# A change to a kernel

A Trainium2 kernel in raw Bass. Each change is traced through the code before it is run; then its result is given, and at the end why.

## The inputs

From the reference program:

~~~python
kernel_name = 'mk_decoder_postln_d2_seqx_r8_d99d10'
~~~

The reference program's inputs, by name, type and shape:

~~~text
x: float32 [64, 128, 128]
ctx_1024: float32 [64, 77, 128]
fside_BxSxS2_0: float32 [64, 128, 77]
mask_BxSxS2_ik1: int32 [64, 128, 77]
L0_attn_fw_Win: float32 [128, 512]
L0_attn_fw_convw: float32 [256, 4]
L0_attn_fw_convb: float32 [256]
L0_attn_fw_Wx: float32 [256, 40]
L0_attn_fw_Wdt: float32 [8, 256]
L0_attn_fw_bdt: float32 [256]
L0_attn_fw_Alog: float32 [256, 16]
L0_attn_fw_D: float32 [256]
L0_attn_fw_Wout: float32 [256, 128]
L0_attn_bw_Win: float32 [128, 512]
L0_attn_bw_convw: float32 [256, 4]
L0_attn_bw_convb: float32 [256]
L0_attn_bw_Wx: float32 [256, 40]
L0_attn_bw_Wdt: float32 [8, 256]
L0_attn_bw_bdt: float32 [256]
L0_attn_bw_Alog: float32 [256, 16]
L0_attn_bw_D: float32 [256]
L0_attn_bw_Wout: float32 [256, 128]
L0_attn_fwn_w: float32 [128]
L0_attn_fwn_b: float32 [128]
L0_attn_fin_w: float32 [128]
L0_attn_fin_b: float32 [128]
L0_attn_ff_W1: float32 [128, 256]
L0_attn_ff_b1: float32 [256]
L0_attn_ff_W2: float32 [256, 128]
L0_attn_ff_b2: float32 [128]
L0_xattn_wq_k: float32 [128, 128]
L0_xattn_wq_b: float32 [128]
L0_xattn_wk_k: float32 [128, 128]
L0_xattn_wk_b: float32 [128]
L0_xattn_wv_k: float32 [128, 128]
L0_xattn_wv_b: float32 [128]
L0_xattn_wo_k: float32 [128, 128]
L0_xattn_wo_b: float32 [128]
L0_ffn_ln1_g: float32 [128]
L0_ffn_ln1_b: float32 [128]
L0_ffn_ln2_g: float32 [128]
L0_ffn_ln2_b: float32 [128]
L0_ffn_wq: float32 [128, 128]
L0_ffn_bq: float32 [128]
L0_ffn_wk: float32 [128, 128]
L0_ffn_bk: float32 [128]
L0_ffn_wv: float32 [128, 128]
L0_ffn_bv: float32 [128]
L0_ffn_wo: float32 [128, 128]
L0_ffn_bo: float32 [128]
L0_ffn_gate_w: float32 [128, 8]
L0_ffn_gate_b: float32 [8]
L0_ffn_w1: float32 [8, 128, 512]
L0_ffn_b1: float32 [8, 512]
L0_ffn_w2: float32 [8, 512, 128]
L0_ffn_b2: float32 [8, 128]
L1_attn_Wq: float32 [128, 128]
L1_attn_Wk: float32 [128, 128]
L1_attn_Wv: float32 [128, 128]
L1_attn_Wo: float32 [128, 128]
L1_attn_qn_w: float32 [8]
L1_attn_kn_w: float32 [8]
L1_xattn_wq_w: float32 [128, 128]
L1_xattn_wq_b: float32 [128]
L1_xattn_wk_w: float32 [128, 128]
L1_xattn_wk_b: float32 [128]
L1_xattn_wv_w: float32 [128, 128]
L1_xattn_wv_b: float32 [128]
L1_xattn_wo_w: float32 [128, 128]
L1_xattn_wo_b: float32 [128]
L1_ffn_clip_x: float32 [1]
L1_ffn_clip_down: float32 [1]
L1_ffn_w_gate: float32 [352, 128]
L1_ffn_w_up: float32 [352, 128]
L1_ffn_w_down: float32 [128, 352]
~~~

## The kernel

This version passes the check below. Parts that the changes do not touch are left out, as marked.

~~~python
from contextlib import ExitStack
import numpy as np
import concourse.bass as bass
from concourse import mybir
F32 = mybir.dt.float32
BF16 = mybir.dt.bfloat16
I32 = mybir.dt.int32
ALU = mybir.AluOpType
ACT = mybir.ActivationFunctionType
AX = mybir.AxisListType
P = 128
B, S, D = 64, 128, 128
S2 = 77
H, DH = 16, 8
GB = 4
NG = B // GB
GT = GB * S
EPS = 1e-5
MASK = (125.0, 61.0 * 2 ** 17, 9.0 * 2 ** 9)
class Count:
    def __init__(self, sem, per):
        self.sem, self.per = sem, per
    def at(self, t, j=0):
        v = t * self.per + j
        return max(v, 0) if isinstance(v, int) else v
class Chain:
    def __init__(self, sem):
        self.sem, self.base, self.n = sem, 0, 0
    def start(self, base):
        self.base, self.n = base, 0
    def next(self):
        self.n += 1
        return self.base + self.n
def looped(eng, sem, turns, per, prologue, body, tail):
    chain = Chain(sem)
    prologue(eng, chain)
    base = chain.n
    chain.start(base)
    body(eng, chain, 0)
    base += chain.n
    with eng.Fori(1, turns - 1) as i:
        chain.start((i - 1) * per + base)
        body(eng, chain, i)
    assert chain.n == per, chain.n
    base += (turns - 2) * per
    chain.start(base)
    body(eng, chain, turns - 1)
    chain.start(base + chain.n)
    tail(eng, chain)
def attention(nc, const, banks, tag, x_in, x_out, wq, wk, wv, wo, scale, bq=None, bk=None, bv=None, bo=None,
              ctx=None, mask=None, gate=None, ln=None, rms=None, normed=True):
    sk = S if ctx is None else S2
    kt = GB * sk
    PARTS = 3
    K_TIMES = (3, 2, 1)
    Q_ROWS = (0, 8 * DH, 10 * DH)
    K_ROWS = ((0, 0, 3), (8 * DH, 3, 6))
    FILLS = len(Q_ROWS) + len(K_ROWS)
    T_AT = 2
    VC, VT = 16, 32
    VW = H // 2 * VC
    TURNS = NG // 2
# ... lines 63 to 75 stand in the diff
    uses = sorted(slot, key=lambda u: slot[u])
    NU = len(uses)
    nu = {u: n for n, u in enumerate(uses)}
    Q, K = ("qn", "kn") if rms else ("q", "k")
    part_slot = (slot[Q], slot[K])
    LOADS = 1 + (ctx is not None) + (mask is not None)
    def due(z, now, i, l, last):
        g = 2 * i + l + (1 if z >= 0 else 2)
        return now == z % 16 and not (last and g >= NG), g, (1 - l if z >= 0 else l)
    with ExitStack() as st:
        def sb(name, shape, dt=F32):
            return st.enter_context(nc.sbuf_tensor(f"{tag}_{name}", shape, dt))
        def sem(name, per=1):
            return Count(nc.alloc_semaphore(f"{tag}_{name}"), per)
        dram_q = nc.dram_tensor(f"{tag}_q_parts", (2, PARTS, P, GT), BF16, kind="Internal").ap()
        dram_k = nc.dram_tensor(f"{tag}_k_parts", (2, sum(K_TIMES), P, kt), BF16, kind="Internal").ap()
        w = sb("w", [P, 4, D])
        bqk = sb("bqk", [P, 2])
        bvb = sb("bvb", [P, D])
        bob = sb("bob", [P, D])
        lnw = sb("lnw", [P, 2, D])
        xp = sb("xp", [P, 2, GB, D])
        xr = sb("xr", [P, 2, GB, D])
        cx = sb("cx", [P, GB, D]) if ctx is not None else None
        mi = sb("mi", [P, GB, S2], I32) if mask is not None else None
        hidden = sb("hidden", [P, 2, GB, S2], BF16) if mask is not None else None
        hide = sb("hide", [P, 2, P], BF16) if mask is not None else None
        gp = sb("gp", [P, 2, GB, S2]) if gate is not None else None
        xn = sb("xn", [P, GB, D]) if ln is not None else None
        xT = sb("xT", [P, GT])
        cT = sb("cT", [P, kt]) if ctx is not None else xT
        qf = sb("qf", [P, 2, GT])
        qr = sb("qr", [P, 2, GT])
        qp = sb("qp", [P, 2, PARTS, GT], BF16)
        qtok = sb("qtok", [P, 2, GB, D]) if rms else None
        sq = sb("sq", [P, 2, GB * D]) if rms else None
        ms = sb("ms", [P, 3, 2, GB * H]) if rms else None
        eps = sb("eps", [P, 1]) if rms else None
        Qs = sb("Qs", [P, 2, H, GT], BF16)
        Ks = sb("Ks", [P, 2, H, kt], BF16)
        vS = sb("vS", [P, 2, GB, D])
        vB = sb("vB", [P, 2, H, VT])
        sm = sb("sm", [P, 2, H, S2]) if mask is not None else None
        den = sb("den", [P, 8, H]) if gate is not None else None
        nm = sb("nm", [P, 2, 3, H])
        nmp = sb("nmp", [P, 2, PARTS, H], BF16)
        nmT = sb("nmT", [P, 2, S], BF16)
        pT = sb("pT", [P, 2, H, S])
        ou = sb("ou", [P, 2, S])
        rden = sb("rden", [P, H])
        on = sb("on", [P, D])
        oT = sb("oT", [P, S])
        r = sb("r", [P, 2, D])
        stat = sb("stat", [P, 2, 8])
        var = sb("var", [P, 2, 2])
        lst = sb("lst", [P, GB, 8]) if ln is not None else None
        lvar = sb("lvar", [P, 2, GB]) if ln is not None else None
        s_w = sem("weights"); s_setup = sem("setup"); s_zero = sem("zeroed"); s_zero1 = sem("second_stacks_zeroed"); s_xp = sem("x_loaded"); s_xr = [sem(f"residual_loaded{l}", 16) for l in range(2)]
        s_xpfree = sem("x_used"); s_pb = sem("proj_written", NU); s_pf = sem("proj_evacuated", NU)
        s_hi = sem("hi_ready", 2); s_r1 = sem("rest1_ready", 2)
        s_mid = sem("mid_ready", 2); s_lo = sem("lo_ready", 2)
        s_ps = sem("parts_stored", 16 * (PARTS + 1)); s_stk = [sem(f"stack_loaded{l}", 16 * FILLS) for l in range(2)]
        s_ln = sem("front_var", 1); s_lp = sem("front_pow", 1); s_xn = sem("front_norm", 1); s_xs = sem("front_centred"); s_xm = sem("front_scaled")
        s_neg = sem("neg_ready"); s_sq = sem("squares", 2); s_ms = sem("sums_of_squares", 2); s_rt = sem("roots"); s_qn = sem("qk_normed", 2); s_inv = sem("root_inverses")
        s_S = sem("scores", 4); s_Sf = sem("scores_used", 4); s_nmp = sem("max_parts"); s_T = sem("max_transposed")
        s_nmT = sem("max_rows"); s_st = sem("shifted", 4); s_e = sem("exp", 4)
        s_gp = [sem(f"gate_loaded{l}", 16) for l in range(2)]; s_tw = sem("weights_turned", 4); s_ev = sem("weights_copied", 4)
        s_mx = sem("row_maxima", 4) if mask is not None else None
        s_pg = sem("gated", 4); s_vb = sem("values_spread"); s_pv = sem("pv", 4); s_ou = sem("pv_evacuated")
        s_ot = sem("out_turned"); s_on = sem("out_normed"); s_o2 = sem("out_turned_back"); s_oT = sem("oT")
        s_y = sem("y"); s_r = sem("residual"); s_v = sem("var"); s_pw = sem("pow"); s_xo = sem("x_done") if normed else s_r
        s_xb = sem("residual_biased"); s_store = sem("stored"); s_bq = sem("q_bias_scaled"); s_dve = nc.alloc_semaphore(f"{tag}_dve_done")
        s_pool = nc.alloc_semaphore(f"{tag}_pool_chain")
        s_step = nc.alloc_semaphore(f"{tag}_passed")
        s_use = s_st if gate is None else s_S
        s_read = s_Sf if gate is None else s_e
        bankS, bankT, bankO, bankP, bankM, bankY = banks[0:2], banks[2:4], banks[4], banks[5], banks[6], banks[7]
        bankMb = bankM.bitcast(BF16)
        NZ = 2 + (gate is None) + (sk < P)
        zeros = half_pow[:, 0:1].unsqueeze(1).to_broadcast([P, H, GT // 2])
# ... lines 156 to 159 left out
        def columns(t, half, u, lo, n):
            c = 2 * half + u
# ... lines 162 to 167 left out
        def _(sp):
# ... lines 169 to 199 left out
            def save_parts(g, par):
# ... lines 201 to 206 left out
                for part, times in enumerate(K_TIMES):
                    save(dram_k[par, at:at + times], qp[:, 1, part:part + 1, 0:kt].to_broadcast([P, times, kt]))
# ... lines 209 to 252 left out
            turn(TURNS - 1, last=True)
            for l in range(2):
                store(NG - 2 + l, l)
            sp.wait_ge(s_store.sem, NG * 16)
        @block.tensor
        def _(pe):
            def use(g, u):
                pe.wait_ge(s_pf.sem, s_pf.at(g, nu[u]))
            def done(ins):
                ins.then_inc(s_pb.sem, 1)
            def prep(u, g, par):
                use(g, u)
                if u == "x":
                    if ln is not None:
                        pe.wait_ge(s_xn.sem, s_xn.at(g + 1))
                    else:
                        pe.wait_ge(s_xp.sem, (g + 1) * 16 * LOADS)
                    for b in range(GB):
                        src = xn[:, b, :] if ln is not None else xp[:, par, b, :]
                        ins = pe.transpose(bankP[:, b * S:(b + 1) * S], src, ident[:])
                if u == "c":
                    for b in range(GB):
                        ins = pe.transpose(bankP[:, b * S2:(b + 1) * S2], cx[0:S2, b, :], ident[0:S2, 0:S2])
                if u == "q":
                    ins = pe.matmul(bankP[:], w[:, 0, :], xT[:], start=True, stop=True)
                if u == "k":
                    ins = pe.matmul(bankP[:, 0:kt], w[:, 1, :], cT[:], start=True, stop=True)
                if u in ("qt", "kt"):
                    for b in range(GB):
                        ins = pe.matmul(bankP[:, b * S:(b + 1) * S], xT[:, b * S:(b + 1) * S], w[:, 0 if u == "qt" else 1, :],
                                        start=True, stop=True)
                if u in ("qn", "kn"):
                    t = 0 if u == "qn" else 1
                    pe.wait_ge(s_qn.sem, s_qn.at(g, t + 1))
                    for b in range(GB):
                        ins = pe.transpose(bankP[:, b * S:(b + 1) * S], qtok[:, t, b, :], ident[:])
                if u == "v":
                    for b in range(GB):
                        ins = pe.matmul(bankP[0:sk, b * D:(b + 1) * D], cT[:, b * sk:(b + 1) * sk], w[:, 2, :],
                                        start=True, stop=True)
                done(ins)
            def scores(i, lb, c):
                b, l, q = 8 * i + lb, lb // GB, lb % GB
                if c == 0 and q == 0:
                    pe.wait_ge(s_stk[l].sem, s_stk[l].at(i + 1))
                    if mask is not None:
                        pe.wait_ge(s_neg.sem, s_neg.at(2 * i + l + 1))
                pe.wait_ge(s_read.sem, s_read.at(b, c + 1 - 2))
                if mask is not None:
                    o = bankS[c % 2][:, 0:4 * sk].rearrange("p (h k) -> p h k", h=4)
                    for part in range(2):
                        pe.matmul(o, hide[:, part, :], hidden[:, l, q, :].unsqueeze(1).to_broadcast([P, 4, S2]),
                                  start=(part == 0), stop=False)
                for h in range(4):
                    hh = 4 * c + h
                    ins = pe.matmul(bankS[c % 2][:, h * sk:(h + 1) * sk], Qs[:, l, hh, q * S:(q + 1) * S],
                                    Ks[:, l, hh, q * sk:(q + 1) * sk], start=(mask is None), stop=(mask is None or h == 3))
                ins.then_inc(s_S.sem, 1)
            def turn_max(b, lb):
                pe.wait_ge(s_nmp.sem, s_nmp.at(b + 1))
                pe.wait_ge(s_r.sem, s_r.at(b - 3))
                pe.sem_inc(s_step, 1)
                pe.transpose(bankMb[0:PARTS * H, 0:S], nmp[:, lb % 2].rearrange("p a h -> p (a h)"),
                             identb[:]).then_inc(s_T.sem, 1)
            def shifted(b, lb, c):
                l, q = lb // GB, lb % GB
                pe.wait_ge(s_nmT.sem, s_nmT.at(b + 1))
                pe.wait_ge(s_e.sem, s_e.at(b, c + 1 - 2))
                for h in range(4):
                    hh = 4 * c + h
                    o = bankT[c % 2][0:sk, h * S:(h + 1) * S]
                    pe.matmul(o, Ks[:, l, hh, q * sk:(q + 1) * sk], Qs[:, l, hh, q * S:(q + 1) * S],
                              start=True, stop=False)
                    ins = pe.matmul(o, sel[:, hh, 0:sk], nmT[:, lb % 2, :], start=False, stop=True)
                ins.then_inc(s_st.sem, 1)
            def turn_weights(b, lb, c):
                pe.wait_ge(s_pg.sem, s_pg.at(b, c + 1))
                pe.wait_ge(s_ev.sem, s_ev.at(b, c + 1 - 2))
                for h in range(4):
                    ins = pe.transpose(bankT[c % 2][0:sk, h * S:(h + 1) * S], sm[:, lb % 2, 4 * c + h, :], ident[:])
# ... lines 333 to 347 stand in the diff
                pe.wait_ge(s_ou.sem, s_ou.at(b + 1))
                pe.wait_ge(s_oT.sem, s_oT.at(b))
                pe.sem_inc(s_step, 1)
                for half in range(2):
                    ins = pe.transpose(bankY[:, half * VW:(half + 1) * VW], ou[:, half, :], ident[:])
                ins.then_inc(s_ot.sem, 1)
            def turn_back(b):
                pe.wait_ge(s_on.sem, s_on.at(b + 1))
                pe.transpose(bankY[:, 0:S], on[:], ident[:]).then_inc(s_o2.sem, 1)
            def out(b):
                pe.wait_ge(s_oT.sem, s_oT.at(b + 1))
                pe.wait_ge(s_r.sem, s_r.at(b))
                if gate is None:
                    pe.wait_ge(s_nmT.sem, s_nmT.at(min(b + 4, B) if isinstance(b, int) else b + 4))
                pe.matmul(bankM[:, 0:D], oT[:], w[:, 3, :], start=True, stop=True).then_inc(s_y.sem, 1)
            def step(i, lb, c, live):
                b = 8 * i + lb
                if live(0):
                    scores(i, lb, c)
                if gate is not None:
                    if live(1):
                        turn_weights(b - 1, (lb - 1) % 8, c)
                else:
                    if c == max_at and live(1):
                        turn_max(b - 1, (lb - 1) % 8)
                    k, chunk = turned_chunk(c)
                    if live(k):
                        shifted(b - k, (lb - k) % 8, chunk)
                if live(2):
                    values(b - 2, (lb - 2) % 8, c)
                if c == 1 and live(3):
                    turn_out(b - 3)
                if c == out_at and live(4):
                    out(b - 4)
                if c == 3 and live(3):
                    turn_back(b - 3)
            def slots(i, lb, c, last):
                for u in uses:
                    now, g, par = due(slot[u], 4 * (lb % GB) + c, i, lb // GB, last)
                    if now:
                        prep(u, g, par)
            def turn(i, first=False, last=False):
                for lb in range(8):
                    for c in range(4):
                        step(i, lb, c, lambda k: not (first and lb < k))
                        slots(i, lb, c, last)
            for g in range(2):
                for u in uses:
                    if g == 0 or slot[u] < 0:
                        prep(u, g, g)
                    if g == 0 and u == "x":
                        pe.wait_ge(s_w.sem, 16 * NW)
            pe.wait_ge(s_zero.sem, NZ)
            if mask is not None:
                pe.wait_ge(s_setup.sem, 1)
            turn(0, first=True)
            with pe.Fori(1, TURNS - 1) as i:
                turn(i)
            turn(TURNS - 1, last=True)
            for k in range(TAIL):
                for c in range(4):
                    step(TURNS, k, c, lambda n: k < n)
        @block.scalar
        def _(act):
            def clear_queries(par, zeroed):
                act.activation(Qs[:, par].bitcast(F32), zeros, ACT.Copy, scale=0.0).then_inc(zeroed, 1)
            def scale_bias():
                act.wait_ge(s_w.sem, 16 * NW)
                if rms or bq is not None:
                    act.activation(bqk[:, 0:1], bqk[:, 0:1], ACT.Copy, scale=scale).then_inc(s_bq.sem, 1)
                    act.wait_ge(s_bq.sem, 1)
            def evac(g, u, dst, src, **k):
                act.wait_ge(s_pb.sem, s_pb.at(g, nu[u] + 1))
                act.activation(dst, src, ACT.Identity, **k).then_inc(s_pf.sem, 1)
            def prep(u, g, par):
                if u == "x":
                    evac(g, "x", xT[:], bankP[:])
                if u == "c":
                    evac(g, "c", cT[:], bankP[:, 0:kt])
                if u in ("qt", "kt"):
                    t = 0 if u == "qt" else 1
                    act.wait_ge(s_pb.sem, s_pb.at(g, nu[u] + 1))
                    act.wait_ge(s_ms.sem, s_ms.at(g - 1, t + 1))
                    act.activation(sq[:, t, :], bankP[:], ACT.Square).then_inc(s_sq.sem, 1)
                    act.wait_ge(s_pf.sem, s_pf.at(g - 1, nu["qn" if t == 0 else "kn"] + 1))
                    evac(g, u, qtok[:, t].rearrange("p b d -> p (b d)"), bankP[:])
                if u in ("q", "k", "qn", "kn"):
                    t = 0 if u[0] == "q" else 1
                    n, bias = ((GT, bq), (kt, bk))[t]
                    act.wait_ge(s_lo.sem, s_lo.at(g - 1, t + 1))
                    k = {"scale": scale} if t == 0 else {}
                    if rms:
                        k = {"scale": bqk[:, t:t + 1]}
                    elif bias is not None:
                        k["bias"] = bqk[:, t:t + 1]
                    evac(g, u, qf[:, t, 0:n], bankP[:, 0:n], **k)
            def root(g):
                act.wait_ge(s_ms.sem, s_ms.at(g + 1))
                act.wait_ge(s_qn.sem, s_qn.at(g))
                act.activation(ms[:, 1], ms[:, 0], ACT.Sqrt, scale=1.0 / DH, bias=eps[:]).then_inc(s_rt.sem, 1)
            def exp(b, lm, c):
                p = lm % 2
                act.wait_ge(s_pv.sem, s_pv.at(b - 2, c + 1))
                act.wait_ge(s_st.sem, s_st.at(b, c + 1))
                src = bankT[c % 2][0:sk, :]
                act.activation(pT[0:sk, p, 4 * c:4 * c + 4, :].rearrange("p h t -> p (h t)"), src, ACT.Exp).then_inc(s_e.sem, 1)
            def exp_rows(b, lm, c):
                act.wait_ge(s_mx.sem, s_mx.at(b, c + 1))
                act.sem_inc(s_step, 1)
                if c == 0:
                    act.wait_ge(s_tw.sem, s_tw.at(b - 1))
                    act.sem_inc(s_step, 1)
                for h in range(4 * c, 4 * c + 4):
                    ins = act.activation(sm[:, lm % 2, h, :], bankS[c % 2][:, (h - 4 * c) * S2:(h - 4 * c + 1) * S2], ACT.Exp, bias=nm[:, lm % 2, 0, h:h + 1],
                                         accum_out=den[:, lm, h:h + 1])
                ins.then_inc(s_e.sem, 1)
            def step(i, lb, c, live):
                b = 8 * i + lb
# ... lines 466 to 472 stand in the diff
                    if c > 0 and live(0):
                        exp_rows(b, lb, c - 1)
                else:
                    k, chunk = turned_chunk(c)
                    if live(k):
                        exp(b - k, (lb - k) % 8, chunk)
                if c == 0 and live(4):
                    act.wait_ge(s_o2.sem, s_o2.at(b - 4 + 1))
                    act.wait_ge(s_y.sem, s_y.at(b - 4))
                    act.activation(oT[:], bankY[:, 0:S], ACT.Copy).then_inc(s_oT.sem, 1)
            def slots(i, lb, c, last):
                for u in uses:
                    now, g, par = due(slot[u], 4 * (lb % GB) + c, i, lb // GB, last)
                    if u != "v" and now:
                        prep(u, g, par)
                if rms:
                    now, g, par = due(root_at, 4 * (lb % GB) + c, i, lb // GB, last)
                    if now:
                        root(g)
            def turn(i, first=False, last=False):
                for lb in range(8):
                    for c in range(4):
                        step(i, lb, c, lambda k: not (first and lb < k))
                        slots(i, lb, c, last)
            clear_queries(0, s_zero.sem)
            for g in range(2):
                for u in uses:
                    if rms and u == "qn":
                        if g == 0:
                            act.wait_ge(s_setup.sem, 1)
                        root(g)
                    if u != "v" and (g == 0 or slot[u] < 0):
                        prep(u, g, g)
                    if g == 0 and u == "x":
                        scale_bias()
                if g == 0:
                    clear_queries(1, s_zero1.sem)
            turn(0, first=True)
            with act.Fori(1, TURNS - 1) as i:
                turn(i)
            turn(TURNS - 1, last=True)
            for k in range(TAIL):
                for c in range(4):
                    step(TURNS, k, c, lambda n: k < n)
        @block.vector
        def _(dve):
            dve.memset(Ks[:, 0], 0.0).then_inc(s_zero.sem, 1)
            def front_stats(v, ch, g, par):
                v.wait_ge(s_xp.sem, (g + 1) * 16 * LOADS)
                v.wait_ge(s_xn.sem, s_xn.at(g))
                for b in range(GB):
                    ins = v.bn_stats(lst[:, b, 0:6], xp[:, par, b, :])
                ins.then_inc(ch.sem, 1)
                v.wait_ge(ch.sem, ch.next())
                v.sem_inc(s_step, 1)
                for b in range(GB):
                    ins = v.bn_aggr(lst[:, b, 6:8], lst[:, b, 0:6])
                ins.then_inc(ch.sem, 1)
                v.wait_ge(ch.sem, ch.next())
                v.wait_ge(s_lp.sem, s_lp.at(g))
                v.tensor_scalar(lvar[:, 0, :], lst[:, :, 7], EPS, None, ALU.add).then_inc(s_ln.sem, 1)
            def front_norm(v, ch, g, par):
                v.wait_ge(s_lp.sem, s_lp.at(g + 1))
                v.wait_ge(s_pf.sem, s_pf.at(g - 1, nu["x"] + 1))
                for b in range(GB):
                    ins = v.tensor_scalar(xn[:, b, :], xp[:, par, b, :], lst[:, b, 6:7], lvar[:, 1, b:b + 1],
                                          ALU.subtract, ALU.mult)
                ins.then_inc(s_xs.sem, 1)
            def front_scale(v, ch, g, par):
                v.wait_ge(s_xs.sem, s_xs.at(g + 1))
                v.sem_inc(s_xpfree.sem, 1)
                v.tensor_tensor(xn[:], xn[:], lnw[:, 0, :].unsqueeze(1).to_broadcast([P, GB, D]), ALU.mult).then_inc(s_xm.sem, 1)
            def front_shift(v, ch, g, par):
                v.wait_ge(s_xm.sem, s_xm.at(g + 1))
                v.tensor_tensor(xn[:], xn[:], lnw[:, 1, :].unsqueeze(1).to_broadcast([P, GB, D]), ALU.add).then_inc(s_xn.sem, 1)
            def masks(v, ch, g, par):
                v.wait_ge(s_xp.sem, (g + 1) * 16 * LOADS)
                v.wait_ge(s_S.sem, s_S.at((g - 1) * GB))
                v.tensor_scalar(hidden[:, par], mi[:], 1.0, -MASK[0], ALU.subtract, ALU.mult).then_inc(s_neg.sem, 1)
            def squares(v, ch, g, t):
# ... lines 553 to 560 left out
            def rms_norm(v, ch, g, t):
                v.wait_ge(s_inv.sem, s_inv.at(g + 1))
                v.wait_ge(s_pf.sem, s_pf.at(g, nu["qt" if t == 0 else "kt"] + 1))
                q4 = qtok[:, t].rearrange("p b (d h) -> p b d h", d=DH)
                v.tensor_tensor(q4, q4, ms[:, 2, t, :].rearrange("p (b h) -> p b h", h=H).unsqueeze(2).to_broadcast([P, GB, DH, H]), ALU.mult).then_inc(s_qn.sem, 1)
            def high(v, ch, g, t):
                n = (GT, kt)[t]
# ... lines 568 to 570 left out
            def middle(v, ch, g, t):
                n = (GT, kt)[t]
# ... lines 573 to 583 left out
            work = [(slot["v"] + later["v"], value_rows), (part_slot[0] + later["high"], lambda v, ch, g, par: high(v, ch, g, 0)),
                    (part_slot[1] + later["high"], lambda v, ch, g, par: high(v, ch, g, 1)),
                    (part_slot[0] + later["middle"], lambda v, ch, g, par: middle(v, ch, g, 0)),
                    (part_slot[1] + later["middle"], lambda v, ch, g, par: middle(v, ch, g, 1))]
            if ln is not None:
                work += list(zip(norm_at, (front_stats, front_norm, front_scale, front_shift)))
# ... lines 590 to 616 left out
            def maxima_rows(v, ch, b, lm):
                v.wait_ge(s_T.sem, s_T.at(b + 1))
                v.wait_ge(s_st.sem, s_st.at(b - 1))
                v.tensor_copy(nmT[0:PARTS * H, lm % 2, :], bankMb[0:PARTS * H, 0:S]).then_inc(s_nmT.sem, 1)
# ... lines 621 to 708 left out
        def _(pool):
            ins = pool.memset(vB[:], 0.0)
# ... lines 711 to 713 left out
            if gate is None:
                for p in range(2):
                    for half in range(2):
                        for u in range(2):
                            pool.memset(columns(vB[:, p], half, u, DH, 1), 1.0).then_inc(s_pool, 1)
# ... lines 719 to 743 left out
            def rest1(g, t):
                n = (GT, kt)[t]
# ... lines 746 to 748 left out
            def low(g, t):
                n = (GT, kt)[t]
# ... lines 751 to 755 left out
            work = [(norm_at[0] if ln is not None else 2 if mask is not None else slot[turned] + 1, front),
                    (part_slot[0] + later["high"], lambda g: rest1(g, 0)), (part_slot[1] + later["high"], lambda g: rest1(g, 1)),
                    (part_slot[0] + later["middle"], lambda g: low(g, 0)), (part_slot[1] + later["middle"], lambda g: low(g, 1))]
            work.sort(key=lambda z: z[0])
            def spread(i, b, lm):
# ... lines 761 to 767 left out
                for half in range(2):
                    for u in range(2):
                        ins = pool.tensor_copy(columns(vB[0:sk, p], half, u, 0, DH), src[:, half, u])
# ... lines 771 to 815 left out
def experts(nc, const, banks, x, x1, y, a):
# ... lines 817 to 820 left out
    TILES = B * S // P
# ... lines 822 to 828 left out
    with ExitStack() as st:
        def sb(name, shape, dt=F32):
            return st.enter_context(nc.sbuf_tensor(f"moe_{name}", shape, dt))
        def sem(name, per=1):
            return Count(nc.alloc_semaphore(f"moe_{name}"), per)
        rows_in = nc.dram_tensor("moe_rows_in", (SORTED * P, DN), F32, kind="Internal").ap()
        results = nc.dram_tensor("moe_results", (B * S + SORTED * P, D), F32, kind="Internal").ap()
# ... lines 836 to 893 left out
        results_g = results[0:B * S].rearrange("(g b t) d -> g t b d", b=GB, t=S)
# ... lines 895 to 958 left out
        def _(pe):
            pe.wait_ge(s_set.sem, 1)
            pe.wait_ge(s_wf.sem, 16 * NWF)
            def front(g, l):
# ... lines 963 to 966 left out
                for b in range(GB):
                    ins = pe.transpose(banks[l][:, b * S:(b + 1) * S], hs[:, l, b, 0:D], ident[:])
                ins.then_inc(s_tp.sem, 1)
            def logits(g, l):
                pe.wait_ge(s_hT.sem, s_hT.at(g + 1))
                pe.sem_inc(s_step, 1)
                for b in range(GB):
                    ins = pe.matmul(all_logits[:, g, b, :], hT[:, l, b * S:(b + 1) * S], gws[:], start=True, stop=True)
# ... lines 975 to 1041 left out
        def _(act):
# ... lines 1043 to 1075 left out
            def w2_copied(q, j):
# ... lines 1077 to 1080 left out
                act.activation(w2e[:, j].rearrange("p c d -> p (c d)"), w2s[:, e].rearrange("p c d -> p (c d)"), ACT.Copy).then_inc(s_w2.sem, 1)
# ... lines 1082 to 1254 left out
        def _(pool):
# ... lines 1256 to 1270 left out
            then(pool.iota(spare[:].rearrange("p q b -> p (q b)"), [[P, SORTED]], base=B * S + 1, channel_multiplier=1, allow_small_or_imprecise_dtypes=True))
# ... lines 1272 to 1322 left out
def mamba(nc, const, banks, x, y, a):
# ... lines 1324 to 1389 left out
    with ExitStack() as st:
        def sb(name, shape, dt=F32):
            return st.enter_context(nc.sbuf_tensor(f"m_{name}", shape, dt))
        def sem(name, per=1):
# ... lines 1394 to 1413 left out
        xTp = sb("xTp", [P, GB, PADS + S])
# ... lines 1415 to 1535 left out
        def _(pe):
# ... lines 1537 to 1539 left out
            def piece(at, what, n, g, l, d):
# ... lines 1541 to 1548 left out
                if name == "xT":
                    pe.wait_ge(s_x.sem, s_x.at(g + 1))
                    pe.sem_inc(s_step, 1)
                    for b in range(GB):
                        ins = pe.matmul(o[:, b * S:(b + 1) * S], xg[:, l, b, :], turned_by[d][:], start=True, stop=True)
                if name in ("c0", "c1"):
                    if part == 0:
                        pe.wait_ge(s_pf[6].sem, s_pf[6].at(at("xT")[1] + 1))
                    ins = pe.matmul(o, wck[:, d, part, c * P:(c + 1) * P], xTp[:, :, part:part + S], start=(part == 0),
# ... lines 1558 to 1568 left out
                if name == "o":
                    if part == 0:
                        ins = pe.matmul(o, turned_by[d][:], xg[:, l].rearrange("p b d -> p (b d)"), start=True, stop=False)
                    else:
                        pe.wait_ge(s_yz.sem, s_yz.at(n + 1))
                        for b in (2 * part - 2, 2 * part - 1):
                            for c in range(NC):
                                ins = pe.matmul(o[:, b * D:(b + 1) * D], yd[:, c, b * S:(b + 1) * S], wo[:, d, c, :], start=False,
                                                stop=(b == GB - 1 and c == NC - 1))
                    end = part == 2
                if name == "yT":
# ... lines 1580 to 1582 left out
                    for b in (2 * part, 2 * part + 1):
                        pe.matmul(o[:, b * S:(b + 1) * S], nrm[:, 0, b, :], ident[:], start=True, stop=False)
                        ins = pe.matmul(o[:, b * S:(b + 1) * S], nrm[:, 1, b, :], flip[:], start=False, stop=True)
# ... lines 1586 to 1589 left out
                if name == "f":
                    if part == 0:
                        pe.wait_ge(s_md.sem, s_md.at(g + 1))
                    for b in (2 * part, 2 * part + 1):
                        for c in range(NC):
                            pe.matmul(o[:, b * D:(b + 1) * D], md[:, c, b * S:(b + 1) * S], w2[:, c, :], start=(c == 0), stop=False)
                        ins = pe.matmul(o[:, b * D:(b + 1) * D], yTb[:, b * S:(b + 1) * S], ident[:], start=False, stop=True)
# ... lines 1597 to 1644 left out
        def _(act):
# ... lines 1646 to 1648 left out
            act.activation(cb[:], cb[:], ACT.Copy, scale=0.5).then_inc(s_act, 1)
            act.activation(wo[:], wo[:], ACT.Copy, scale=0.5).then_inc(s_act, 1)
            act.activation(nw[:, 1:2], nw[:, 1:2], ACT.Copy, scale=2.0).then_inc(s_act, 1)
# ... lines 1652 to 1658 left out
            def prep(at, n, d, what):
# ... lines 1660 to 1663 left out
                if what == "xT":
                    o, free = src("xT")
                    act.activation(xTp[:, :, PADS:], o.rearrange("p (b t) -> p b t", b=GB), ACT.Copy).then_inc(free, 1)
# ... lines 1667 to 1677 left out
                if what == "xd":
# ... lines 1679 to 1682 left out
                    act.activation(xd[:], o[0:XM, :], ACT.Copy)
                    act.activation(ch_hi[CROW:, :], o[CROW:CROW + NS, :], ACT.Copy).then_inc(s_hi.sem, 1)
                    act.activation(Cs[0:NS, d, :], o[CROW:CROW + NS, :], ACT.Copy).then_inc(free, 1)
                    act.wait_ge(s_pf[7].sem, s_pf[7].at(at("xd")[1] + 1))
                    act.sem_inc(s_xd.sem, 1)
                if what == "move":
                    act.wait_ge(s_rest.sem, s_rest.at(n + 1))
                    act.activation(ch_mid[CROW:, :], ch_r[CROW:, :], ACT.Copy).then_inc(s_mid.sem, 1)
                    act.activation(Cs[32:32 + NS, d, :], ch_r[CROW:, :], ACT.Copy).then_inc(s_Csh.sem, 1)
# ... lines 1692 to 1708 left out
            def output(at, g, d):
# ... lines 1710 to 1712 left out
                act.activation(nrm[:, d].rearrange("p b d -> p (b d)"), banks[k], ACT.Copy).then_inc(s_pf[k].sem, 1)
# ... lines 1714 to 1718 left out
            def forward(at, g, l, what):
# ... lines 1720 to 1732 left out
                elif what == "f":
                    act.wait_ge(s_o.sem, s_o.at(g))
                    act.activation(ff[:].rearrange("p b d -> p (b d)"), banks[k], ACT.Copy).then_inc(s_pf[k].sem, 1)
# ... lines 1736 to 1897 left out
        def _(pool):
# ... lines 1899 to 1917 left out
            def prep(n, d, what):
# ... lines 1919 to 1924 left out
                if what == "far":
                    pool.wait_ge(s_dtu.sem, s_dtu.at(n + 1))
                    pool.sem_inc(s_step, 1)
                    pool.memset(dt[:, d].rearrange("p c (b t) -> p (c b) t", t=S)[:, :, 0:1], FAR).then_inc(s_dt.sem, 1)
# ... lines 1929 to 1970 left out
def quantized(nc, const, banks, x, y, a):
    I = 352
    IC = 3
# ... lines 1974 to 1979 left out
    with ExitStack() as st:
        def sb(name, shape, dt=F32):
            return st.enter_context(nc.sbuf_tensor(f"q_{name}", shape, dt))
        def sem(name, per=1):
# ... lines 1984 to 2002 left out
        kt = sb("kt", [P, IC])
# ... lines 2004 to 2057 left out
        def _(pe):
# ... lines 2059 to 2075 left out
            def turned(g):
# ... lines 2077 to 2079 left out
                for b in range(GB):
                    ins = pe.transpose(bankAb[:, b * S:(b + 1) * S], xqb[:, b * S:(b + 1) * S], identb[:])
# ... lines 2082 to 2101 left out
            def down(g, par):
# ... lines 2103 to 2105 left out
                for b in range(GB):
                    for c in range(IC):
                        n = P if c < 2 else IL
                        ins = pe.matmul(banks[2 + par][:, b * D:(b + 1) * D], hq[0:n, par, c, b * S:(b + 1) * S], wdT[0:n, c, :],
# ... lines 2110 to 2117 left out
        def _(act):
# ... lines 2119 to 2121 left out
            act.activation(wT[:].rearrange("p c d -> p (c d)"), bankAb[:, 0:2 * IC * P], ACT.Copy).then_inc(s_wT.sem, 1)
            act.wait_ge(s_wt.sem, s_wt.at(0, 2))
            act.activation(wdT[:, 0:2, :].rearrange("p c d -> p (c d)"), bankAb[:, 0:2 * D], ACT.Copy)
            act.activation(wdT[0:IL, 2, :], bankAb[0:IL, 2 * D:3 * D], ACT.Copy).then_inc(s_wT.sem, 1)
            act.wait_ge(s_k.sem, s_k.at(1))
            def copied(g, par):
                act.wait_ge(s_xt.sem, s_xt.at(g + 1))
                act.wait_ge(s_gu.sem, s_gu.at(g - 1))
                act.activation(xT[:, par, :], bankAb[:, 0:GT], ACT.Copy).then_inc(s_xT.sem, 1)
# ... lines 2131 to 2134 left out
            def tanh(g):
                for c in range(IC):
                    act.wait_ge(s_gu.sem, s_gu.at(g, c + 1))
                    act.wait_ge(s_h.sem, s_h.at(g - 1, c + 1))
                    act.activation(th[:, c, :], banks[2 + 2 * c], ACT.Tanh, scale=kt[:, c:c + 1]).then_inc(s_th.sem, 1)
# ... lines 2140 to 2175 left out
        def _(dve):
# ... lines 2177 to 2191 left out
            def prologue(v, ch):
# ... lines 2193 to 2221 left out
                v.tensor_scalar(kt[:], wscale[:, 0:IC], scl[:, 0:1], 0.5, ALU.mult, ALU.mult).then_inc(ch.sem, 1)
# ... lines 2223 to 2225 left out
                v.tensor_tensor(kk[:], kk[:], kt[:], ALU.mult).then_inc(s_k.sem, 1)
# ... lines 2227 to 2354 left out
def build(nc, a, out, stages="MXFNYQ"):
# ... lines 2356 to 2376 left out
    with ExitStack() as st:
        banks = [st.enter_context(nc.psum_tensor(f"bank{n}", [P, 512], F32))[:] for n in range(8)]
        const = constants(nc, st, banks)
        x = a["x"]
        for n, stage in enumerate(stages):
            y = out if n == len(stages) - 1 else nc.dram_tensor(f"x_stage{n}", (B, S, D), F32, kind="Internal").ap()
            if stage == "F":
                x1 = nc.dram_tensor("x_ffn", (B, S, D), F32, kind="Internal").ap()
# ... lines 2385 to 2397 left out
HEADS = [8 * half + 2 * j + u for half in range(2) for u in range(2) for j in range(4)]
TILED = ("L1_attn_qn_w", "L1_attn_kn_w")
def kernel(**inputs):
# ... lines 2401 to 2419 left out
    out = nc.dram_tensor("out_x", (B, S, D), F32, kind="ExternalOutput").ap()
    build(nc, a, out)
    return run_bass_kernel_spmd(nc, [arrays], core_ids=[0]).results[0]["out_x"]
~~~

## The check

Each version is built for the chip and then run in the instruction-level simulator with its race detector on. The run must end, and the outputs must be finite and agree with the reference within bounds. A version can fail by a data race, a semaphore race, a deadlock, NaN or inf, wrong values, a read of memory that it has not written, or a refusal by the build. The simulator fills memory that was never written with NaN and refuses most reads of bytes that still belong to an earlier tile. The race detector takes semaphore waits and drains, with what follows from them, as order. Queue order serves between TensorE's matmuls and transposes, except in the row-tile case below; on another engine it does not order a compute instruction's write after an earlier compute instruction's read, whatever the distance. It also counts as data races, when nothing orders them, two engines on one PSUM bank and 32-partition quadrant, reads included; two matmuls from different row tiles of one tiling mode into one bank and quadrant; and two Pool instructions in which different Q7 cores both read or both write the same 16 partitions, the cores being counted from each operand's start partition. A wait on an engine's compute instruction covers its earlier compute instructions. Most reads of SBUF or PSUM bytes last written under another tensor's name are refused, padding included.

## Change 1, to the kernel above

~~~diff
--- before.py
+++ after.py
@@ -63,13 +63,13 @@
     TAIL = 6
     ident, identb, ones_row, sel = const["ident"], const["identb"], const["ones_row"], const["sel"]
     half_pow = const["half_pow"]
-    norm_at = (-12, -11, -8, -7)
+    norm_at = (-12, -8, -4, -3)
     if rms:
-        slot = {"x": -11, "qt": -10, "kt": -9, "qn": -2, "kn": -1, "v": 3}
+        slot = {"x": -10, "qt": -9, "kt": -8, "qn": -2, "kn": -1, "v": 3}
         later = {"v": 1, "high": 2, "middle": 3}
         squares_at, root_at, inverse_at, norm_slots = (-8, -7), -6, -4, (-3, -2)
     elif ln is not None:
-        slot, later = {"x": -6, "q": -5, "k": -4, "v": 3}, {"v": 3, "high": 1, "middle": 2}
+        slot, later = {"x": -2, "q": -1, "k": 0, "v": 3}, {"v": 3, "high": 1, "middle": 2}
     else:
         slot, later = {"x": -7, "q": -5, "c": -4, "k": -3, "v": 3}, {"v": 3, "high": 1, "middle": 2}
     max_at, out_at = (1, 3) if gate is None else (0, 2)
@@ -333,15 +333,15 @@
                 ins.then_inc(s_tw.sem, 1)
             def values(b, lb, c):
                 if c == 0:
-                    pe.wait_ge(s_ou.sem, s_ou.at(b))
+                    pe.wait_ge(s_ou.sem, s_ou.at(b - 1))
                     pe.wait_ge(s_vb.sem, s_vb.at(b + 1))
                 if gate is not None:
                     pe.wait_ge(s_ev.sem, s_ev.at(b, c + 1))
                 else:
                     pe.wait_ge(s_e.sem, s_e.at(b, c + 1))
-                half = c // 2
+                at = 2 * S * (lb % 2) + c // 2 * S
                 for j in range(4):
-                    ins = pe.matmul(bankO[j * VT:(j + 1) * VT, half * S:(half + 1) * S], vB[:, lb % 2, 4 * c + j, :],
+                    ins = pe.matmul(bankO[j * VT:(j + 1) * VT, at:at + S], vB[:, lb % 2, 4 * c + j, :],
                                     pT[:, lb % 2, 4 * c + j, :], start=(c % 2 == 0), stop=(c % 2 == 1))
                 ins.then_inc(s_pv.sem, 1)
             def turn_out(b):
@@ -466,7 +466,8 @@
                 if c == 0 and live(3):
                     act.wait_ge(s_pv.sem, s_pv.at(b - 3 + 1))
                     act.wait_ge(s_ot.sem, s_ot.at(b - 3))
-                    act.activation(ou[:].rearrange("p a t -> p (a t)"), bankO[:, 0:2 * S], ACT.Copy).then_inc(s_ou.sem, 1)
+                    p = (lb - 3) % 2
+                    act.activation(ou[:].rearrange("p a t -> p (a t)"), bankO[:, 2 * S * p:2 * S * (p + 1)], ACT.Copy).then_inc(s_ou.sem, 1)
                 if gate is not None:
                     if c == 0 and live(1):
                         exp_rows(b - 1, (lb - 1) % 8, 3)
~~~

### Trace

1. Hunks in order.
 - Hunk 1a: `norm_at` goes from (-12, -11, -8, -7) to (-12, -8, -4, -3). It places `front_stats`, `front_norm`, `front_scale`, `front_shift` on the vector queue and `front` on the Pool queue (`lst`, `lvar`, `xn`).
 - Hunk 1b: rms slots x, qt, kt go from -11, -10, -9 to -10, -9, -8 (`bankP`, `xT`, `qtok`, `sq`).
 - Hunk 1c: ln slots x, q, k go from -6, -5, -4 to -2, -1, 0 (`bankP`, `xT`, `qf`, and through `part_slot` the part splitting).
 - Hunk 2: `values` waits `s_ou.at(b - 1)` instead of `s_ou.at(b)`, and writes `bankO[.., at:at+S]` with `at = 2*S*(lb%2) + c//2*S`.
 - Hunk 3: the scalar evacuation to `ou` reads `bankO[:, 2*S*p : 2*S*(p+1)]` with `p = (lb-3)%2`.

2. Hunk 1c, the sign of k's slot. `due` uses `g = 2*i + l + (1 if z >= 0 else 2)`. For q (z=-1), `now == 15` in unit l gives group 2i+l+2, parity l. For k (z=0), `now == 0` in unit l gives group 2i+l+1, parity 1-l. With i=0, l=0, k handles g=1; with l=1, g=2, whose x and q ran at positions 14 and 15 of l=0. The middle trip i=3, l=0 gives k g=7, after x and q of g=7 at l=1 of i=2. The last trip i=15 has `NG=32`: l=0 gives g=31, and l=1 gives g=32, which `last and g >= NG` skips; x and q for 32 and 33 are skipped too.

3. Do the prologues match? Both PE and ACT use `g == 0 or slot[u] < 0` (ACT leaving out v), so g=0 runs x, q, k, v and g=1 runs x, q only. `uses` is sorted by slot: x, q, k, v, as before, so `nu` keeps its order and `s_pb`/`s_pf` stay sequential. `use(1, "k")` waits `s_pf.at(1, 2)`, met by x and q of g=1.

4. Does x of the next group overwrite `xT` too soon? v of g+1 reads `cT`, which is `xT` in self-attention, at position 3; x of g+2 comes at 14. ACT's overwrite waits for `s_pb` of x, which PE issues behind v. That closes on the counts.

5. Does x wait for something scheduled later? PE at -2 waits `s_xn.at(g+1)`, and `front_shift` is at -3, with stats -12, norm -8 and scale -4 before it. The Pool `front` sits at -12, ahead of -8. In `front_norm`, `s_pf.at(g - 1, nu["x"] + 1)` is the previous group's x, sixteen positions back. For rms, x at -10 with `front_shift` at -3 would stall if ln were also given, but before the edit x at -11 preceded -7 as well, so the passing program cannot combine them.

6. rms positions: squares at -8 and -7 follow qt at -9 and kt at -8; root -6, inverse -4, norms -3 and -2, then qn -2 and kn -1. ACT's qt waits `s_ms.at(g - 1, ...)`, which is a group old. The body of `squares` is left out, but its position is one after its producer. No cycle shows.

7. Part splitting for ln: high at 0 and 1, middle at 1 and 2. These now have z >= 0, and `due` assigns g=2i+l+1 to them, matching the q of position 15 of the previous unit. q's evacuation waits `s_lo.at(g - 1, 1)`, whose low part sits at position 1 of the preceding unit, ahead of 15. The SP placement of `save_parts` and the stack loads is left out; about 13 positions remain before the next unit, and nothing printed shows a cycle.

8. Hunks 2 and 3, column agreement. `values(b - 2, (lb - 2) % 8, c)` writes for batch m with m%2, and `p = (lb - 3) % 2` for batch b-3 is that batch's parity, since 8i is even. Batch 0 uses columns 0..255, batch 1 uses 256..511. In the tail lb=0 gives (-3)%2 = 1, batch 253 modulo parity is odd: agreement. The total is 512 fp32, exactly one bank.

9. Accumulation bits: `start=(c % 2 == 0)` clears the whole 2 KiB bank on the quadrant. The PSUM page of the Trainium skill states that only bits go, not data. Batch m c=0 clears while batch m-1's halves are complete (its c=3 was issued earlier on PE), so no open sum is lost.

10. What orders `values(m, c=0)` against the evacuation of batch m-1? The new wait `s_ou.at(m - 1)` needs m-1 increments, that is batches 0..m-2. Evacuation m-1 is the m-th increment. Take m=1: the wait is for `s_ou >= 0`, vacuous. For m=9 it needs 8 increments, so evacuation of batch 8 may be running.

11. Does another wait cover it? ACT issues evacuation m-1 at step m+2, c=0 (for m=1, step 3), before any exp in that step. PE issues `values(m, c=0)` in the same step and position, so a covering wait must name an ACT product from that evacuation onward, or something derived from it.
 - gate None: the wait `s_e.at(m, 1)` names the exp of chunk 0. `turned_chunk` is left out, but `shifted(b - k, ...)` stands before `values` and chunk 0 must precede it. If chunk 0's exp ran in that very step and position it would come behind the evacuation on ACT.

12. Test that exception. Four chunks per batch run one per position; chunk 0 through 3 must satisfy `values` at step m+2, positions 0..3. `turn_max(b - 1)` stands at `max_at` = 1, that is step m+1 position 1, and a k that varies with c implies chunk 0 at step m+1 after position 1, or at the latest position 0 of m+2. The printed lines do not settle gate None alone, so the gated form is needed.

13. gate given: `values` waits `s_ev.at(m, 1)`. That follows `turn_weights(m, ..., 0)` at step m+1 position 0, which waits `s_pg.at(m, 1)`, from `exp_rows(m, lb, 0)` at step m position 1. At step m+2 position 0 PE also runs `scores(m+2, 0)`, waiting `s_e.at(m+2, -1)`, met by `exp_rows(m+1, ..., 2)` at ACT step m+1, c=3; and `turn_weights(m+1, ..., 0)`, waiting `s_pg.at(m+1, 1)`, from ACT step m+1, c=1, and `s_ev.at(m+1, -1)`, batch m's third copy. All precede evacuation m-1 on ACT. `turn_out(m-1)`, with `s_ou.at(m)`, is at c == 1, behind the write. Nothing printed orders the pair.

14. The reverse direction: the evacuation waits `s_pv.at(m)`, covering batch m-1's four increments only, so `values(m, 0)` may start while it reads. Disjoint columns do not help: the PSUM page of the Trainium skill says a collision is per bank and 32-partition quadrant, whatever the columns. PE writes quadrants 0..3 of `bankO` and ACT reads all 128 partitions of it.

15. Weighing. The slot moves trace clean as far as printed. The double-buffered halves share one bank, and the relaxed wait removed the only edge between PE's c=0 writes of batch m and ACT's read of batch m-1, every batch. Values would come out right, with no hang in view. The forecast is a PSUM bank conflict on `bankO`, reported as a data race; the smaller risk is in the unseen SP placement.

Verdict before the run: it fails with a data race (chance of passing: 4 in 100).

### Result

The version failed with a data race.

~~~text
PsumBankConflict: PSUM bank conflict (core 0): Activation READ(bank4) and the earlier PE WRITE(bank4) both use PSUM bank 4, partitions 0-31, and nothing orders them: the earlier instruction is PE instruction #2916 and engine Activation is only synchronized with PE instructions through #2905.
Prior Instruction I-10218 :  PE Matmult wait:S[x0_weights_copied]>=5 out=[dt.float32@bank4_set+256:[[512, 32], [1, 128]]] in=[dt.float32@x0_pT_set+2048:[[4096, 128], [1, 128]], dt.float32@x0_vB_set+512:[[1024, 128], [1, 32]]] start_tensor_calc=True stop_tensor_calc=False tile_size=(128, 32) tile_position=(0, 0) 
Current Instruction I-12441 : ACT Activation wait:S[x0_out_turned]>=0 out=[dt.float32@x0_ou_set:[[256, 128], [1, 256]]] in=[dt.float32@bank4_set:[[512, 128], [1, 256]], 0, 1, 0] func=ActivationFunctionType.Copy  update:S[x0_pv_evacuated]++1
~~~

## Trying a fix

Steps 10 to 15 found it. PE #2916, waiting `s_ev` >= 5, is batch 1's first `values` matmul at `bank4+256`; ACT's read of batch 0 covers PE only through #2905. `s_ou.at(b - 1)` is 0. Restoring `s_ou.at(b)` orders them; all eight banks have users.

~~~diff
--- before.py
+++ after.py
@@ -334,5 +334,5 @@
             def values(b, lb, c):
                 if c == 0:
-                    pe.wait_ge(s_ou.sem, s_ou.at(b - 1))
+                    pe.wait_ge(s_ou.sem, s_ou.at(b))
                     pe.wait_ge(s_vb.sem, s_vb.at(b + 1))
                 if gate is not None:
~~~

Batch b's writes now follow evacuation b-1, which itself follows batch b-1's `s_pv` increments, so bank 4 is ordered both ways. The wait is the passing version's, and the alternating columns still agree, so it adds no cycle. The slot moves and the column offset stay. The risk is a stall or race in a later stage, where SP and front positions rest on left-out lines, which the first fault would have hidden. Chance of passing: 77 in 100.

The patched version passed the check.

The run confirms that restoring `s_ou.at(b)` orders bank 4, and that the slot moves, column offset and copy pass together; none was tested alone, and the patched version was not run on a chip. The patch cures the fault. It gives up the overlap of batch b's matmuls with the copy of batch b-1, so the alternating columns remain but serve no overlap of the two; in one bank they never made it safe.

## Why change 1 failed

The rule that decides is one PSUM bank and one 32-partition quadrant, whatever the columns; it comes from the stated check and the Trainium skill's PSUM page. Before the change, `s_ou.at(b)` on PE and `s_pv.at(b - 3 + 1)` on ACT together protected `bankO`.

A chip would be harmed when the two overlap: the page gives `PSUM_COLLISION`, status 1004, and mostly wrong data for the colliding read.

The trace in hindsight. The forecast was right. Steps 13 and 14 decided it.

False steps:
- Step 2, "`NG=32`" and "i=15": NG = 64/4 = 16 and TURNS = 8. The last trip i=7 gives k g=15, then skips 16; x and q skip 16 and 17.
- Step 5, "sixteen positions back": counted from `front_norm` at -8, the previous group's x at -2 - 16 = -18 is ten positions back; it is still earlier, so the conclusion stands.
- Step 7, low part "of the preceding unit": q of g=n+2 at position 15 and low of g=n+1 at position 1 are in the same unit n.
- Step 8, "batch 253": 8*8-3 = 61, also odd.
- Step 15, "Values would come out right": the disjoint columns support this only as long as the accesses do not collide. On a chip the colliding read mostly gets wrong data.

Steps 6, 7 and 12 rested on left-out lines (`squares`, SP placement, `turned_chunk`). The failing run settled the gated form only. The patched version keeps all the slot moves, rms and ln, and passed with them, so the smaller risk of step 15, SP placement, did not come true.

To carry over. When a PSUM tile is double-buffered by columns and a wait is relaxed by one batch, check that the two halves lie in different banks or different 32-partition quadrants; if not, another wait must still order the matmul after the other engine's read.
